# A change to a kernel

A Trainium2 kernel in raw Bass. Each change is traced through the code before it is run; then its result is given, and at the end why.

## The inputs

From the reference program:

~~~python
kernel_name = 'mk_decoder_postln_d1_seqx_r8_3fd1f5'
~~~

The reference program's inputs, by name, type and shape:

~~~text
x: float32 [16, 128, 128]
ctx_1024: float32 [16, 128, 128]
L0_attn_w_qkv: float32 [384, 128]
L0_attn_w_out: float32 [128, 128]
L0_attn_b_out: float32 [128]
L0_xattn_Wq: float32 [128, 8]
L0_xattn_bq: float32 [8]
L0_xattn_Wout: float32 [128, 128]
L0_xattn_bout: float32 [128]
L0_ffn_Wg: float32 [128, 8]
L0_ffn_bg: float32 [8]
L0_ffn_W1: float32 [8, 128, 256]
L0_ffn_b1: float32 [8, 256]
L0_ffn_W2: float32 [8, 256, 128]
L0_ffn_b2: float32 [8, 128]
L0_ffn_gamma: float32 [128]
L0_ffn_beta: float32 [128]
~~~

## The kernel

This version passes the check below. Parts that the changes do not touch are left out, as marked.

~~~python
from contextlib import ExitStack
import concourse.bass as bass
import numpy as np
from concourse import mybir
ALU = mybir.AluOpType
ACT = mybir.ActivationFunctionType
AX_X = mybir.AxisListType.X
F32 = mybir.dt.float32
BF16 = mybir.dt.bfloat16
F32R = mybir.dt.float32r
U32 = mybir.dt.uint32
P = 128
B = 16
S = P
D = P
H, HD = 16, 8
SCALE = HD ** -0.5
QUAD = 4
WIDE = 32
SLOT = 64
PIECES = 6
MROW = PIECES * HD
K_AT = H * SLOT + 2 * HD
STACK = K_AT + H * SLOT
XC = 8
NF = S // 2 + 1
TOPK = int(2 * np.log(256))
E, FF = 8, 256
CH = FF // P
NCH = E * CH
G = 4
GT = B // G
EPS = 1e-5
SELECTED = -1.0e30
WARM_UP = 7
QKV = 3 * D + 2 * XC
DEEP = 4
LOADS = ((0, 1), (1, 4), (4, 8), (8, 12), (12, 16))
TURNED_Q = 3
ROPE_DVE = 2
def constant_tables():
# ... lines 42 to 46 left out
    weight = np.where((np.arange(NF) == 0) | (np.arange(NF) == S // 2), 1.0, 2.0) / (S * B * XC)
    tables = {
# ... lines 49 to 52 left out
        "expert_no": np.tile(np.arange(E), (P, GT)),
# ... lines 54 to 65 left out
    at, cols = 0, {}
# ... lines 67 to 70 left out
def wait(eng, sem, value):
    if isinstance(value, int) and value <= 0:
        return
    eng.wait_ge(sem, value)
def build_program(nc, a, out):
    with ExitStack() as ctx:
        def sb(name, shape, dt=F32):
            return ctx.enter_context(nc.sbuf_tensor(name, shape, dt))
        def sem(name):
            return ctx.enter_context(nc.semaphore(name))
        score_pair = ctx.enter_context(nc.psum_tensor("score_pair", [P, 1024], F32))
        scoreT_pair = ctx.enter_context(nc.psum_tensor("scoreT_pair", [P, 1024], F32))
        bank = [score_pair[:, 0:512], score_pair[:, 512:1024], scoreT_pair[:, 0:512], scoreT_pair[:, 512:1024]]
        bank += [ctx.enter_context(nc.psum_tensor(f"bank{i}", [P, 512], F32)) for i in range(4, 8)]
        qkv_bank, turn_bank, pv_bank, out_bank = bank[4:8]
        hidden_bank = bank[0:4]
        expert_bank = bank[4:6] + bank[2:4]
        cols, n_cols = table_columns()
        table = sb("table", [P, n_cols])
        def tab(name, p=P):
            return table[0:p, cols[name][0]:cols[name][1]]
        ident = tab("ident")
# ... lines 93 to 99 left out
        B_OUT, GAMMA, BETA = range(3)
# ... lines 101 to 106 left out
        gate_b = sb("gate_b", [P, E])
        gate_w = sb("gate_w", [P, E])
        w1 = sb("w1", [P, E * FF])
        w1_part = sb("w1_part", [P, 2, E * FF], F32R)
        b1 = sb("b1", [P, NCH])
        w2 = sb("w2", [P, NCH, D])
        b2d = sb("b2d", [GT * E, GT, D])
        early = sb("early", [P, NCH * GT * P])
        hT = early[:, :].rearrange("p (c n) -> p c n", c=NCH)
        xT, cT = (early[:, i * B * S:(i + 1) * B * S].rearrange("p (n s) -> p n s", n=B) for i in range(2))
# ... lines 117 to 125 left out
        x_kept = qT_all[:, :, :, :].rearrange("p g c s -> p (g c s)").bitcast(F32).rearrange("p (g n d) -> p g n d", g=G, n=GT)
# ... lines 127 to 161 left out
        rs2 = sb("rs2", [P, GT])
        x2 = sb("x2", [P, GT, D])
        x2b = sb("x2b", [P, G, GT * D])
        x2T = sb("x2T", [P, GT * P])
        x2T_part = sb("x2T_part", [P, 2, GT * P], F32R)
        logit = sb("logit", [P, GT, E])
        top = sb("top", [P, GT, E])
# ... lines 169 to 174 left out
        hot = sb("hot", [P, 2, GT, E])
        hotw = sb("hotw", [P, 2, GT, E])
        gate = sb("gate", [P, G, GT * E])
        gate_now = sb("gate_now", [P, GT * E])
        gateT = sb("gateT", [GT * E, P])
        acc = x_ext[:, :, 0:D].rearrange("p (g n) d -> p g n d", g=G)
        x1b = x1_all[:, :, 0:D].rearrange("p (g n) d -> p g n d", g=G)
        vk_all = x_ext[:, :, D + XC:D + 2 * XC]
        scaled = sb("scaled", [P, 2, 2, E // 2 * D])
        four = sb("four", [P, E // 2 * D])
        two = sb("two", [P, 2, 2 * D])
        one = sb("one", [P, D])
        st3 = sb("st3", [P, GT, 6])
        mv3 = sb("mv3", [P, GT, 2])
        ve3 = sb("ve3", [P, GT])
# ... lines 190 to 197 left out
        names = """attn_w cross_w cross_b small_tables first_ident late_tables proj_w bout_in rows_ready w1_in late_w b2_blocks ident_cast apart cleared ones_ready q_tr q_T v_cleared b2_clear
# ... lines 199 to 201 left out
            x1_ready q_nat
            k_freq kf_ready q_freq spec_sum spec_part lag_ready corr_ready corr_copied topk
            expc_ready expk_ready krec_ready sel_ready circ_ready mix_ready mix_kept
            vx_ready x_out x_kept y2_sum y2_stats y2_aggr ve2_ready rs2_ready x2_ready x2b_ready x2_tr x2T_ready x2T_high x2T_low w1_high w1_low
            logit_ready route gap_ready egap_ready gate_ready gate_tr gateT_ready b2_mixed acc_ready
            hidden hT_ready experts scaled four_ready two_ready one_ready added gate_kept stored
            y3_stats y3_aggr ve3_ready rs3_ready yn_ready z_ready z_stats z_aggr ve4_ready rs4_ready
            res_ready""".split()
        s = {n: sem(n) for n in names}
# ... lines 211 to 214 left out
        def live(n):
            return 0 <= n < B
        def landed(n):
            return n // DEEP + 1
        def q_landed(n):
            return sum(i % DEEP == n % DEEP for i in range(TURNED_Q, n + 1))
# ... lines 221 to 223 left out
        def w1_quarter(i):
            return slice(i * NCH * D // 4, (i + 1) * NCH * D // 4)
        def apart(dve):
            dve.sem_inc(s["apart"], 1)
        LOGITS_AT, GAP_AT, GATE_AT, MIX_AT, NEXT_MIX_AT = 3, 5, 8, 9, 1
        ALL = slice(0, GT)
        LAST = (slice(0, GT // 2), slice(GT // 2, GT))
        block = ctx.enter_context(nc.Block())
        def load(eng, i):
            first, end = LOADS[i]
            for dst, src in ((xT, a["xT"]), (cT, a["ctxT"])):
                eng.dma_start(dst[:, first:end, :], src[first:end].rearrange("n d s -> d n s")).then_inc(s_x[i], 16)
        @block.sync
        def _(sp):
            load(sp, 0)
            load(sp, 1)
            sp.dma_start(wo[:, 0:D], a["woT"]).then_inc(s["proj_w"], 16)
            sp.dma_start(bias[:, B_OUT, :], a["b_out"].partition_broadcast(P)).then_inc(s["proj_w"], 16)
            load(sp, 2)
            def x_rows(g):
                sp.dma_start(x_ext[:, g * GT:(g + 1) * GT, 0:D], a["x"][g * GT:(g + 1) * GT].rearrange("b s d -> s b d")).then_inc(s_xn[g], 16)
# ... lines 245 to 253 left out
            def late_rows(dst, src):
                sp.dma_start(dst, src).then_inc(s["late_w"], 16)
# ... lines 256 to 272 left out
                    late_rows(gate_b[:, :], a["bg"].partition_broadcast(P))
            def b2_block(n):
                sp.wait_ge(s["b2_clear"], 1)
                sp.dma_start(b2d[n * E:(n + 1) * E, n, :], a["b2"]).then_inc(s["b2_blocks"], 16)
            def q_transpose(n):
                wait(sp, s["scoreT"], 2 * (n - DEEP + 1))
                sp.wait_ge(s["mid_copy"], n + 1)
                sp.wait_ge(s["lo"], n + 1)
                sp.dma_start_transpose(out=qT[n % DEEP][:, :, :], in_=stack[n % 2][:, 0:H * SLOT]).then_inc(s_qT[n % DEEP], 16)
            def spread_maxima(n):
                sp.wait_ge(s["m_T"], n + 1)
                for at in (MROW, SLOT + MROW):
                    rows = slice(at, at + H)
# ... lines 286 to 308 left out
            background_load(15)
            def store(g, tiles):
                sp.wait_ge(s["res_ready"], GT * g + tiles.stop)
                sp.dma_start(out[g * GT + tiles.start:g * GT + tiles.stop].rearrange("n s d -> s n d"), res[:, g, tiles, :])\
                    .then_inc(s["stored"], 16)
            for g in range(G - 1):
                store(g, ALL)
            for tiles in LAST:
                store(G - 1, tiles)
            sp.wait_ge(s["stored"], 16 * (G - 1 + len(LAST)))
        def piece(n, q_row, k_row):
            return bass.AP(stack[n % 2], q_row, [[STACK, P], [K_AT + k_row - q_row, 2], [SLOT, H], [1, HD]])
        def heads(ap):
            return ap.rearrange("p (a h d) -> p a h d", a=2, d=HD)
# ... lines 323 to 325 left out
        def maxima_columns(row):
            return bass.AP(mstack, MROW + row, [[P, P], [2, 2], [SLOT, 2], [QUAD, QUAD]])
# ... lines 328 to 366 left out
        def _(pool):
# ... lines 368 to 413 left out
                pool.tensor_copy(vx[:, g, :, :, :], src).then_inc(s["vx_ready"], 1)
# ... lines 415 to 476 left out
            def rsqrt(call, seen, tiles, aggr, mv, ve, ve_ready, rs, rs_ready):
                pool.wait_ge(s[aggr], seen)
                w = tiles.stop - tiles.start
                pool.tensor_tensor(ve[:, tiles], mv[:, tiles, 1], tab("eps")[:, 0:w], ALU.add).then_inc(s[ve_ready], 1)
                pool.wait_ge(s[ve_ready], call + 1)
                pool.tensor_tensor(rs[:, tiles], ve[:, tiles], tab("minus_half")[:, 0:w], ALU.pow)\
                    .then_inc(s[rs_ready], 1)
            def pre(g):
                rsqrt(g, GT * (g + 1), ALL, "y2_aggr", mv2, ve2, "ve2_ready", rs2, "rs2_ready")
                pool.wait_ge(s["x2_ready"], GT * (g + 1))
                pool.tensor_tensor(x2b[:, g, :].rearrange("p (n d) -> p n d", n=GT), x2[:, :, :],
                                   bias[:, BETA, :].unsqueeze(1).broadcast_to([P, GT, D]), ALU.add)\
                    .then_inc(s["x2b_ready"], 1)
            def rsqrt3(call, seen, tiles=ALL):
                rsqrt(call, seen, tiles, "y3_aggr", mv3, ve3, "ve3_ready", rs3, "rs3_ready")
            def rsqrt4(call, seen, tiles=ALL):
                rsqrt(call, seen, tiles, "z_aggr", mv4, ve4, "ve4_ready", rs4, "rs4_ready")
            def combine(g, n):
                pool.wait_ge(s["scaled"], 2 * (GT * g + n + 1))
                wait(pool, s["two_ready"], GT * g + n)
                pool.tensor_tensor(four[:, :], scaled[:, n % 2, 0, :], scaled[:, n % 2, 1, :], ALU.add)\
                    .then_inc(s["four_ready"], 1)
                pool.wait_ge(s["four_ready"], GT * g + n + 1)
                wait(pool, s["one_ready"], GT * g + n - 1)
                pool.tensor_tensor(two[:, n % 2, :], four[:, 0:2 * D], four[:, 2 * D:4 * D], ALU.add)\
                    .then_inc(s["two_ready"], 1)
            pre(0)
            pre(1)
            for n in range(GT):
                combine(0, n)
            with pool.Fori(1, G - 1) as g:
                rsqrt3(g - 1, GT * g)
                rsqrt4(g - 1, GT * g)
                pre(g + 1)
                for n in range(GT):
                    combine(g, n)
            rsqrt3(G - 2, GT * (G - 1))
            rsqrt4(G - 2, GT * (G - 1))
            for n in range(GT - 1):
                combine(G - 1, n)
            for k, tiles in enumerate(LAST):
                rsqrt3(G - 1 + k, GT * (G - 1) + tiles.stop, tiles)
                if k == 0:
                    combine(G - 1, GT - 1)
                rsqrt4(G - 1 + k, GT * (G - 1) + tiles.stop, tiles)
        @block.scalar
        def _(act):
            act.dma_start(wqkv[:, 0:3 * D], a["wqkvT"]).then_inc(s["attn_w"], 16)
# ... lines 525 to 556 left out
            def softmax_exp(n, u):
                act.wait_ge(s["scoreT"], 2 * n + u + 1)
                wait(act, s["pv"], n - 1)
                act.activation(prob[n % 2][:, 2 * u:2 * u + 2, :, :],
                               scoreT_pair[:, :].rearrange("p (i j s) -> p i j s", i=2, j=QUAD), ACT.Exp, scale=SCALE)\
                    .then_inc(s["prob_ready"], 1)
# ... lines 563 to 567 left out
            def key_spectrum():
                act.wait_ge(s["k_freq"], 1)
                spectrum = qkv_bank[0:NF, 0:2 * P].rearrange("p (a n) -> p a n", a=2)
                act.activation(kf[:, 0, :, :], spectrum, ACT.Copy).then_inc(s["kf_ready"], 1)
                act.activation(kf[:, 1, 0, :], spectrum[:, 1, :], ACT.Copy).then_inc(s["kf_ready"], 1)
                act.activation(kf[:, 1, 1, :], spectrum[:, 0, :], ACT.Copy, scale=-1.0).then_inc(s["kf_ready"], 1)
# ... lines 574 to 641 left out
            softmax_exp(15, 1)
            key_spectrum()
            act.wait_ge(s["late_w"], 16 * n_late)
            act.wait_ge(s["topk"], 2)
            act.activation(expc[:, :], corr[:, :], ACT.Exp, bias=nmax[:, :]).then_inc(s["expc_ready"], 1)
            act.wait_ge(s["topk"], 4)
            act.activation(expk[:, :], best[:, 0:TOPK], ACT.Exp, bias=nmax[:, :], accum_out=ksum[:, :])\
                .then_inc(s["expk_ready"], 1)
            def keep_x_out(g):
                act.wait_ge(s["x_out"], g + 1)
                act.activation(x_kept[:, g, :, :], bank[g].rearrange("p (n d) -> p n d", n=GT), ACT.Copy).then_inc(s["x_kept"], 1)
            def pre(g):
                act.wait_ge(s["x2_tr"], g + 1)
                act.activation(x2T_part[:, 0, :], pv_bank[:, :], ACT.Copy).then_inc(s["x2T_high"], 1)
                act.wait_ge(s["x2T_low"], g + 1)
                act.activation(x2T[:, :], pv_bank[:, :], ACT.Copy).then_inc(s["x2T_ready"], 1)
            def exp_gap(g):
                act.wait_ge(s["gap_ready"], g + 1)
                act.activation(egap[:, :], gap[:, :], ACT.Exp).then_inc(s["egap_ready"], 1)
            def gateT_copy(g):
                act.wait_ge(s["gate_tr"], g + 1)
                act.activation(gateT[:, :], out_bank[0:GT * E, 0:P], ACT.Copy).then_inc(s["gateT_ready"], 1)
            def hidden(g, first, end):
                for c in range(first, end):
                    act.wait_ge(s["hidden"], NCH * g + c + 1)
                    act.activation(hT[:, c, :], hidden_bank[c % 4][:, :], ACT.Relu, bias=b1[:, c:c + 1])\
                        .then_inc(s["hT_ready"], 1)
            def body(g):
                hidden(g, 0, NCH)
                pre(g + 1)
                exp_gap(g + 1)
                gateT_copy(g + 1)
# ... lines 674 to 681 left out
            pre(1)
            exp_gap(1)
            gateT_copy(1)
            with act.Fori(1, G - 1) as g:
                body(g)
            hidden(G - 1, 0, NCH)
        @block.tensor
        def _(pe):
# ... lines 690 to 814 left out
            def key_spectrum():
                pe.wait_ge(s["xe_ready"], B)
                pe.wait_ge(s["late_tables"], 16)
                spectrum(qkv_bank, vk_all, "k_freq")
# ... lines 819 to 930 left out
            def cross_out(g):
                pe.wait_ge(s["vx_ready"], g + 1)
                for n in range(GT):
                    mm = pe.matmul(bank[g][:, n * D:(n + 1) * D],
                                   vx[:, g, n, :, :].rearrange("p r c -> p (r c)"), mix[:, :], start=False, stop=True,
                                   skip_group_check=True)
                mm.then_inc(s["x_out"], 1)
            def x2_transpose(g):
                pe.wait_ge(s["x2_ready"], GT * (g + 1))
                wait(pe, s["x2T_ready"], g)
                for n in range(GT):
                    mm = pe.transpose(pv_bank[:, n * P:(n + 1) * P], x2[:, n, :], ident)
                mm.then_inc(s["x2_tr"], 1)
            def logits(g):
                pe.wait_ge(s["x2T_ready"], g + 1)
                wait(pe, s["acc_ready"], g)
                for n in range(GT):
                    mm = pe.matmul(out_bank[:, n * E:(n + 1) * E], x2T[:, n * P:(n + 1) * P], gate_w[:, :],
                                   start=True, stop=True)
                mm.then_inc(s["logit_ready"], 1)
            def gate_transpose(g):
                pe.wait_ge(s["gate_ready"], g + 1)
                pe.transpose(out_bank[0:GT * E, 0:P], gate_now[:, :], ident).then_inc(s["gate_tr"], 1)
            def b2_mix(g):
                pe.wait_ge(s["gateT_ready"], g + 1)
                pe.matmul(out_bank[:, :], gateT[:, :], b2d[:, :, :].rearrange("p n d -> p (n d)"),
                          start=True, stop=True).then_inc(s["b2_mixed"], 1)
            def hidden(g, first, end):
                if first == 0:
                    pe.wait_ge(s["x2T_low"], g + 1)
                for c in range(first, end):
                    if c >= 4:
                        pe.wait_ge(s["hT_ready"], NCH * g + c - 3)
                    elif c >= 2:
                        wait(pe, s["scaled"], 2 * GT * g + c - 3)
                    else:
                        wait(pe, s["hT_ready"], NCH * g)
                    for k, (w, x) in enumerate(((0, 0), (0, 1), (1, 0))):
                        mm = pe.matmul(hidden_bank[c % 4][:, :], w1_part[:, w, c * P:(c + 1) * P], x2T_part[:, x, :],
                                       start=(k == 0), stop=(k == 2))
                    mm.then_inc(s["hidden"], 1)
            def experts(g, n):
                for half in range(2):
                    k = 2 * n + half
                    wait(pe, s["scaled"], 2 * GT * g + k - 3)
                    for e4 in range(E // 2):
                        e = half * (E // 2) + e4
                        for c in range(CH):
                            f = e * CH + c
                            if n == 0:
                                pe.wait_ge(s["hT_ready"], NCH * g + f + 1)
                            mm = pe.matmul(expert_bank[k % 4][:, e4 * D:(e4 + 1) * D],
                                           hT[:, f, n * P:(n + 1) * P], w2[:, f, :],
                                           start=(c == 0), stop=(c == CH - 1))
                    mm.then_inc(s["experts"], 1)
            def tail(g, more):
                experts(g, 0)
                if more:
                    x2_transpose(g + 1)
                experts(g, 1)
                if more:
                    logits(g + 1)
                experts(g, 2)
                experts(g, 3)
                if more:
                    gate_transpose(g + 1)
            def body(g, more):
                hidden(g, 0, NEXT_MIX_AT)
                b2_mix(g)
                hidden(g, NEXT_MIX_AT, NCH)
                tail(g, more)
# ... lines 1002 to 1005 left out
            stay_busy(2, ident4)
            pe.wait_ge(s["w1_low"], 4)
            pe.wait_ge(s["y2_sum"], 1)
            pe.wait_ge(s["x_kept"], G - 1)
            hidden(0, 0, LOGITS_AT)
            logits(0)
            hidden(0, LOGITS_AT, GATE_AT)
            gate_transpose(0)
            hidden(0, GATE_AT, MIX_AT)
            pe.wait_ge(s["b2_blocks"], 16 * GT)
            b2_mix(0)
            hidden(0, MIX_AT, NCH)
            tail(0, True)
            with pe.Fori(1, G - 1) as g:
                body(g, True)
            body(G - 1, False)
        @block.vector
        def _(dve):
# ... lines 1024 to 1032 left out
            def reciprocal(n):
                dve.wait_ge(s["pv"], n + 1)
                dve.reciprocal(rden[:, :], pv_bank[:, S:2 * S]).then_inc(s["rden_ready"], 1)
# ... lines 1036 to 1222 left out
            def normalise(dst, src, mv, rs, done):
                for n in range(GT):
                    dve.tensor_scalar(dst(n), src(n), mv[:, n, 0:1], rs[:, n:n + 1], ALU.subtract, ALU.mult)\
                        .then_inc(s[done], 1)
            def pre_sums(g):
                if isinstance(g, int) and g == 0:
                    dve.wait_ge(s["x_out"], 1)
                    crossed = bank[0].rearrange("p (n d) -> p n d", n=GT)
                else:
                    dve.wait_ge(s["x_kept"], g)
                    crossed = x_kept[:, g, :, :]
                dve.tensor_tensor(y2[:, :, :], crossed, x1b[:, g, :, :], ALU.add).then_inc(s["y2_sum"], 1)
                dve.wait_ge(s["y2_sum"], g + 1)
                statistics(lambda n: y2[:, n, :], st2, "y2_stats", mv2, "y2_aggr", g)
            def pre_rows(g):
                dve.wait_ge(s["rs2_ready"], g + 1)
                wait(dve, s["x2b_ready"], g)
                wait(dve, s["acc_ready"], g)
                wait(dve, s["x2_tr"], g)
                normalise(lambda n: x2[:, n, :], lambda n: y2[:, n, :], mv2, rs2, "x2_ready")
            ROUTE = 17
            def route(g):
                dve.wait_ge(s["logit_ready"], g + 1)
                dve.tensor_tensor(logit[:, :, :], out_bank[:, 0:GT * E].rearrange("p (n e) -> p n e", n=GT),
                                  gate_b[:, :].unsqueeze(1).broadcast_to([P, GT, E]), ALU.add).then_inc(s["route"], 1)
                r = ROUTE * g
                dve.wait_ge(s["route"], r + 1)
                apart(dve)
                for n in range(GT):
                    dve.max(top[:, n, :], logit[:, n, :]).then_inc(s["route"], 1)
                dve.wait_ge(s["route"], r + 5)
                wait(dve, s["egap_ready"], g)
                dve.tensor_tensor(gap[:, :], top[:, :, 1], top[:, :, 0], ALU.subtract).then_inc(s["gap_ready"], 1)
                for n in range(GT):
                    dve.max_index(idx[:, n, :], top[:, n, :], logit[:, n, :]).then_inc(s["route"], 1)
                dve.wait_ge(s["route"], r + 9)
                dve.tensor_copy(idxf[:, :, :], idx[:, :, 0:2]).then_inc(s["route"], 1)
                dve.wait_ge(s["route"], r + 10)
                for k in range(2):
                    dve.tensor_tensor(hot[:, k, :, :], tab("expert_no").rearrange("p (n e) -> p n e", n=GT),
                                      idxf[:, :, k:k + 1].broadcast_to([P, GT, E]), ALU.is_equal).then_inc(s["route"], 1)
                dve.wait_ge(s["egap_ready"], g + 1)
                dve.tensor_scalar(den[:, :], egap[:, :], 1.0, None, ALU.add).then_inc(s["route"], 1)
                dve.wait_ge(s["route"], r + 13)
                dve.reciprocal(gw[:, 0, :], den[:, :]).then_inc(s["route"], 1)
                dve.wait_ge(s["route"], r + 14)
                dve.tensor_tensor(gw[:, 1, :], egap[:, :], gw[:, 0, :], ALU.mult).then_inc(s["route"], 1)
                dve.wait_ge(s["route"], r + 15)
                for k in range(2):
                    dve.tensor_tensor(hotw[:, k, :, :], hot[:, k, :, :],
                                      gw[:, k, :].unsqueeze(2).broadcast_to([P, GT, E]), ALU.mult).then_inc(s["route"], 1)
                dve.wait_ge(s["route"], r + 17)
                wait(dve, s["gate_tr"], g)
                dve.tensor_tensor(gate_now[:, :], hotw[:, 0, :, :].rearrange("p n e -> p (n e)"),
                                  hotw[:, 1, :, :].rearrange("p n e -> p (n e)"), ALU.add).then_inc(s["gate_ready"], 1)
                dve.wait_ge(s["gate_ready"], g + 1)
                dve.tensor_copy(gate[:, g, :], gate_now[:, :]).then_inc(s["gate_kept"], 1)
            def x2T_rest(g):
                dve.wait_ge(s["x2T_high"], g + 1)
                dve.tensor_tensor(x2T_part[:, 1, :], pv_bank[:, :], x2T_part[:, 0, :].bitcast(F32), ALU.subtract)\
                    .then_inc(s["x2T_low"], 1)
            def start_acc(g):
                dve.wait_ge(s["b2_mixed"], g + 1)
                dve.tensor_tensor(acc[:, g, :, :], out_bank[:, :].rearrange("p (n d) -> p n d", n=GT), x2[:, :, :], ALU.add)\
                    .then_inc(s["acc_ready"], 1)
            def scale(g, n):
                for half in range(2):
                    dve.wait_ge(s["experts"], 2 * (GT * g + n) + half + 1)
                    if half == 0:
                        dve.wait_ge(s["gate_kept"], g + 1)
                        wait(dve, s["four_ready"], GT * g + n - 1)
                    weight = gate[:, g, n * E + half * (E // 2):n * E + (half + 1) * (E // 2)]
                    dve.tensor_tensor(scaled[:, n % 2, half, :].rearrange("p (e d) -> p e d", d=D),
                                      expert_bank[(2 * n + half) % 4][:, :].rearrange("p (e d) -> p e d", d=D),
                                      weight.unsqueeze(2).broadcast_to([P, E // 2, D]), ALU.mult)\
                        .then_inc(s["scaled"], 1)
            def gather(g, n):
                k = GT * g + n
                dve.wait_ge(s["two_ready"], k + 1)
                wait(dve, s["added"], k)
                dve.tensor_tensor(one[:, :], two[:, n % 2, 0:D], two[:, n % 2, D:2 * D], ALU.add)\
                    .then_inc(s["one_ready"], 1)
                dve.wait_ge(s["one_ready"], k + 1)
                dve.wait_ge(s["acc_ready"], g + 1)
                dve.tensor_tensor(acc[:, g, n, :], acc[:, g, n, :], one[:, :], ALU.add).then_inc(s["added"], 1)
                dve.wait_ge(s["added"], k + 1)
                apart(dve)
                dve.bn_stats(st3[:, n, :], acc[:, g, n, :]).then_inc(s["y3_stats"], 1)
                dve.wait_ge(s["y3_stats"], k + 1)
                apart(dve)
                dve.bn_aggr(mv3[:, n, :], st3[:, n, :]).then_inc(s["y3_aggr"], 1)
            def post_sums(g, call, tiles=ALL):
                numbers = range(tiles.start, tiles.stop)
                for n in numbers:
                    dve.wait_ge(s["y3_aggr"], GT * g + n + 1)
                    dve.scalar_tensor_tensor(yn[:, n, :], acc[:, g, n, :], mv3[:, n, 0:1], bias[:, GAMMA, :],
                                             ALU.subtract, ALU.mult).then_inc(s["yn_ready"], 1)
                dve.wait_ge(s["rs3_ready"], call + 1)
                dve.wait_ge(s["x2b_ready"], g + 1)
                for n in numbers:
                    dve.wait_ge(s["yn_ready"], GT * g + n + 1)
                    dve.scalar_tensor_tensor(z[:, n, :], yn[:, n, :], rs3[:, n:n + 1], x2b[:, g, n * D:(n + 1) * D],
                                             ALU.mult, ALU.add).then_inc(s["z_ready"], 1)
                for n in numbers:
                    dve.wait_ge(s["z_ready"], GT * g + n + 1)
                    dve.bn_stats(st4[:, n, :], z[:, n, :]).then_inc(s["z_stats"], 1)
                for n in numbers:
                    dve.wait_ge(s["z_stats"], GT * g + n + 1)
                    apart(dve)
                    dve.bn_aggr(mv4[:, n, :], st4[:, n, :]).then_inc(s["z_aggr"], 1)
            def post_results(g, call, tiles=ALL):
                dve.wait_ge(s["rs4_ready"], call + 1)
                for n in range(tiles.start, tiles.stop):
                    dve.tensor_scalar(res[:, g, n, :], z[:, n, :], mv4[:, n, 0:1], rs4[:, n:n + 1],
                                      ALU.subtract, ALU.mult).then_inc(s["res_ready"], 1)
            def tail(g, more):
                scale(g, 0)
                if more:
                    x2T_rest(g + 1)
                scale(g, 1)
                gather(g, 0)
                if more:
                    route(g + 1)
                for n in range(2, GT):
                    scale(g, n)
                    gather(g, n - 1)
            pre_sums(0)
            pre_rows(0)
            x2T_rest(0)
            route(0)
            start_acc(0)
            pre_sums(1)
            pre_rows(1)
            tail(0, True)
            gather(0, GT - 1)
            with dve.Fori(1, G - 1) as g:
                start_acc(g)
                post_sums(g - 1, g - 1)
                pre_sums(g + 1)
                post_results(g - 1, g - 1)
                pre_rows(g + 1)
                tail(g, True)
                gather(g, GT - 1)
            start_acc(G - 1)
            post_sums(G - 2, G - 2)
            post_results(G - 2, G - 2)
            for n in range(GT - 1):
                scale(G - 1, n)
                if n >= 1:
                    gather(G - 1, n - 1)
            scale(G - 1, GT - 1)
            post_sums(G - 1, G - 1, LAST[0])
            gather(G - 1, GT - 2)
            gather(G - 1, GT - 1)
            post_sums(G - 1, G, LAST[1])
            post_results(G - 1, G - 1, LAST[0])
            post_results(G - 1, G, LAST[1])
def kernel(x, ctx_1024, L0_attn_w_qkv, L0_attn_w_out, L0_attn_b_out, L0_xattn_Wq, L0_xattn_bq, L0_xattn_Wout,
           L0_xattn_bout, L0_ffn_Wg, L0_ffn_bg, L0_ffn_W1, L0_ffn_b1, L0_ffn_W2, L0_ffn_b2, L0_ffn_gamma,
           L0_ffn_beta):
    import concourse.bacc as bacc
    from concourse.bass_utils import run_bass_kernel_spmd
    arrays = {
        "x": x, "xT": x.transpose(0, 2, 1), "ctxT": ctx_1024.transpose(0, 2, 1),
        "wqkvT": L0_attn_w_qkv.T, "woT": L0_attn_w_out.T, "b_out": L0_attn_b_out,
        "xwq": L0_xattn_Wq, "bq": L0_xattn_bq, "xwo": L0_xattn_Wout, "bout": L0_xattn_bout,
        "gate_w": L0_ffn_Wg, "bg": L0_ffn_bg, "w1": L0_ffn_W1, "w2": L0_ffn_W2, "b2": L0_ffn_b2,
        "b1": L0_ffn_b1.reshape(NCH, P).T, "gamma": L0_ffn_gamma, "beta": L0_ffn_beta,
        "tables": np.concatenate(list(constant_tables().values()), 1),
    }
    arrays = {name: np.ascontiguousarray(v) for name, v in arrays.items()}
    nc = bacc.Bacc("TRN2", target_bir_lowering=False, num_devices=1)
    a = {name: nc.dram_tensor(f"in_{name}", v.shape, mybir.dt.from_np(v.dtype), kind="ExternalInput").ap()
         for name, v in arrays.items()}
    out = nc.dram_tensor("out", (B, S, D), F32, kind="ExternalOutput").ap()
    build_program(nc, a, out)
    r = run_bass_kernel_spmd(nc, [{f"in_{name}": v for name, v in arrays.items()}], core_ids=[0])
    return r.results[0]["out"]
~~~

## The check

Each version is built for the chip and then run in the instruction-level simulator with its race detector on. The run must end, and the outputs must be finite and agree with the reference within bounds. A version can fail by a data race, a semaphore race, a deadlock, NaN or inf, wrong values, a read of memory that it has not written, or a refusal by the build. The simulator fills memory that was never written with NaN and refuses most reads of bytes that still belong to an earlier tile.

## Change 1, to the kernel above

~~~diff
--- before.py
+++ after.py
@@ -110,7 +110,9 @@
         w1_part = sb("w1_part", [P, 2, E * FF], F32R)
         b1 = sb("b1", [P, NCH])
         w2 = sb("w2", [P, NCH, D])
-        b2d = sb("b2d", [GT * E, GT, D])
+        b2d = sb("b2d", [3 * GT * E, GT, D])
+        b2_part = sb("b2_part", [3 * GT * E, GT, D], F32R)
+        gate_w_part = sb("gate_w_part", [P, 2, E], F32R)
         early = sb("early", [P, NCH * GT * P])
         hT = early[:, :].rearrange("p (c n) -> p c n", c=NCH)
         xT, cT = (early[:, i * B * S:(i + 1) * B * S].rearrange("p (n s) -> p n s", n=B) for i in range(2))
@@ -162,7 +164,6 @@
         rs2 = sb("rs2", [P, GT])
         x2 = sb("x2", [P, GT, D])
         x2b = sb("x2b", [P, G, GT * D])
-        x2T = sb("x2T", [P, GT * P])
         x2T_part = sb("x2T_part", [P, 2, GT * P], F32R)
         logit = sb("logit", [P, GT, E])
         top = sb("top", [P, GT, E])
@@ -175,15 +176,12 @@
         hot = sb("hot", [P, 2, GT, E])
         hotw = sb("hotw", [P, 2, GT, E])
         gate = sb("gate", [P, G, GT * E])
-        gate_now = sb("gate_now", [P, GT * E])
-        gateT = sb("gateT", [GT * E, P])
+        gate_part = sb("gate_part", [P, 3, GT * E], F32R)
+        gateT = sb("gateT", [3 * GT * E, P], F32R)
         acc = x_ext[:, :, 0:D].rearrange("p (g n) d -> p g n d", g=G)
         x1b = x1_all[:, :, 0:D].rearrange("p (g n) d -> p g n d", g=G)
         vk_all = x_ext[:, :, D + XC:D + 2 * XC]
-        scaled = sb("scaled", [P, 2, 2, E // 2 * D])
-        four = sb("four", [P, E // 2 * D])
-        two = sb("two", [P, 2, 2 * D])
-        one = sb("one", [P, D])
+        odd_sum = sb("odd_sum", [P, 2, D])
         st3 = sb("st3", [P, GT, 6])
         mv3 = sb("mv3", [P, GT, 2])
         ve3 = sb("ve3", [P, GT])
@@ -202,9 +200,9 @@
             x1_ready q_nat
             k_freq kf_ready q_freq spec_sum spec_part lag_ready corr_ready corr_copied topk
             expc_ready expk_ready krec_ready sel_ready circ_ready mix_ready mix_kept
-            vx_ready x_out x_kept y2_sum y2_stats y2_aggr ve2_ready rs2_ready x2_ready x2b_ready x2_tr x2T_ready x2T_high x2T_low w1_high w1_low
+            vx_ready x_out x_kept y2_sum y2_stats y2_aggr ve2_ready rs2_ready x2_ready x2b_ready x2_tr x2T_high x2T_low w1_high w1_low
             logit_ready route gap_ready egap_ready gate_ready gate_tr gateT_ready b2_mixed acc_ready
-            hidden hT_ready experts scaled four_ready two_ready one_ready added gate_kept stored
+            hidden hT_ready experts summed added gate_split b2_high b2_low gate_w_high gate_w_low stored
             y3_stats y3_aggr ve3_ready rs3_ready yn_ready z_ready z_stats z_aggr ve4_ready rs4_ready
             res_ready""".split()
         s = {n: sem(n) for n in names}
@@ -225,9 +223,8 @@
             return slice(i * NCH * D // 4, (i + 1) * NCH * D // 4)
         def apart(dve):
             dve.sem_inc(s["apart"], 1)
-        LOGITS_AT, GAP_AT, GATE_AT, MIX_AT, NEXT_MIX_AT = 3, 5, 8, 9, 1
+        LOGITS_AT, GAP_AT, GATE_AT, MIX_AT, NEXT_MIX_AT = 2, 4, 8, 9, 3
         ALL = slice(0, GT)
-        LAST = (slice(0, GT // 2), slice(GT // 2, GT))
         block = ctx.enter_context(nc.Block())
         def load(eng, i):
             first, end = LOADS[i]
@@ -273,7 +270,9 @@
                     late_rows(gate_b[:, :], a["bg"].partition_broadcast(P))
             def b2_block(n):
                 sp.wait_ge(s["b2_clear"], 1)
-                sp.dma_start(b2d[n * E:(n + 1) * E, n, :], a["b2"]).then_inc(s["b2_blocks"], 16)
+                for i in range(3):
+                    at = i * GT * E + n * E
+                    sp.dma_start(b2d[at:at + E, n, :], a["b2"]).then_inc(s["b2_blocks"], 16)
             def q_transpose(n):
                 wait(sp, s["scoreT"], 2 * (n - DEEP + 1))
                 sp.wait_ge(s["mid_copy"], n + 1)
@@ -313,9 +312,9 @@
                     .then_inc(s["stored"], 16)
             for g in range(G - 1):
                 store(g, ALL)
-            for tiles in LAST:
-                store(G - 1, tiles)
-            sp.wait_ge(s["stored"], 16 * (G - 1 + len(LAST)))
+            for n in range(GT):
+                store(G - 1, slice(n, n + 1))
+            sp.wait_ge(s["stored"], 16 * (G - 1 + GT))
         def piece(n, q_row, k_row):
             return bass.AP(stack[n % 2], q_row, [[STACK, P], [K_AT + k_row - q_row, 2], [SLOT, H], [1, HD]])
         def heads(ap):
@@ -491,34 +490,38 @@
                 rsqrt(call, seen, tiles, "y3_aggr", mv3, ve3, "ve3_ready", rs3, "rs3_ready")
             def rsqrt4(call, seen, tiles=ALL):
                 rsqrt(call, seen, tiles, "z_aggr", mv4, ve4, "ve4_ready", rs4, "rs4_ready")
-            def combine(g, n):
-                pool.wait_ge(s["scaled"], 2 * (GT * g + n + 1))
-                wait(pool, s["two_ready"], GT * g + n)
-                pool.tensor_tensor(four[:, :], scaled[:, n % 2, 0, :], scaled[:, n % 2, 1, :], ALU.add)\
-                    .then_inc(s["four_ready"], 1)
-                pool.wait_ge(s["four_ready"], GT * g + n + 1)
-                wait(pool, s["one_ready"], GT * g + n - 1)
-                pool.tensor_tensor(two[:, n % 2, :], four[:, 0:2 * D], four[:, 2 * D:4 * D], ALU.add)\
-                    .then_inc(s["two_ready"], 1)
+            def b2_rest():
+                pool.wait_ge(s["b2_high"], 1)
+                pool.wait_ge(s["x2b_ready"], 1)
+                low = slice(2 * GT * E, 3 * GT * E)
+                pool.tensor_tensor(b2_part[low, :, :], b2d[low, :, :], b2_part[low, :, :].bitcast(F32), ALU.subtract).then_inc(s["b2_low"], 1)
+            def gate_w_rest():
+                pool.wait_ge(s["gate_w_high"], 1)
+                pool.tensor_tensor(gate_w_part[:, 1, :], gate_w[:, :], gate_w_part[:, 0, :].bitcast(F32), ALU.subtract)\
+                    .then_inc(s["gate_w_low"], 1)
+            gate_w_rest()
             pre(0)
+            b2_rest()
+            pool.wait_ge(s["b2_low"], 1)
             pre(1)
-            for n in range(GT):
-                combine(0, n)
-            with pool.Fori(1, G - 1) as g:
+            for g in range(1, G - 1):
                 rsqrt3(g - 1, GT * g)
                 rsqrt4(g - 1, GT * g)
                 pre(g + 1)
-                for n in range(GT):
-                    combine(g, n)
             rsqrt3(G - 2, GT * (G - 1))
             rsqrt4(G - 2, GT * (G - 1))
-            for n in range(GT - 1):
-                combine(G - 1, n)
-            for k, tiles in enumerate(LAST):
-                rsqrt3(G - 1 + k, GT * (G - 1) + tiles.stop, tiles)
-                if k == 0:
-                    combine(G - 1, GT - 1)
-                rsqrt4(G - 1 + k, GT * (G - 1) + tiles.stop, tiles)
+            def rows3(n):
+                rsqrt3(G - 1 + n, GT * (G - 1) + n + 1, slice(n, n + 1))
+            def rows4(n):
+                rsqrt4(G - 1 + n, GT * (G - 1) + n + 1, slice(n, n + 1))
+            rows3(0)
+            rows3(1)
+            rows4(0)
+            rows3(2)
+            rows4(1)
+            rows3(3)
+            rows4(2)
+            rows4(3)
         @block.scalar
         def _(act):
             act.dma_start(wqkv[:, 0:3 * D], a["wqkvT"]).then_inc(s["attn_w"], 16)
@@ -642,6 +645,9 @@
             softmax_exp(15, 1)
             key_spectrum()
             act.wait_ge(s["late_w"], 16 * n_late)
+            act.activation(gate_w_part[:, 0, :], gate_w[:, :], ACT.Copy).then_inc(s["gate_w_high"], 1)
+            act.wait_ge(s["b2_blocks"], 16 * 3 * GT)
+            act.activation(b2_part[:, :, :], b2d[:, :, :], ACT.Copy).then_inc(s["b2_high"], 1)
             act.wait_ge(s["topk"], 2)
             act.activation(expc[:, :], corr[:, :], ACT.Exp, bias=nmax[:, :]).then_inc(s["expc_ready"], 1)
             act.wait_ge(s["topk"], 4)
@@ -653,14 +659,12 @@
             def pre(g):
                 act.wait_ge(s["x2_tr"], g + 1)
                 act.activation(x2T_part[:, 0, :], pv_bank[:, :], ACT.Copy).then_inc(s["x2T_high"], 1)
-                act.wait_ge(s["x2T_low"], g + 1)
-                act.activation(x2T[:, :], pv_bank[:, :], ACT.Copy).then_inc(s["x2T_ready"], 1)
             def exp_gap(g):
                 act.wait_ge(s["gap_ready"], g + 1)
                 act.activation(egap[:, :], gap[:, :], ACT.Exp).then_inc(s["egap_ready"], 1)
             def gateT_copy(g):
                 act.wait_ge(s["gate_tr"], g + 1)
-                act.activation(gateT[:, :], out_bank[0:GT * E, 0:P], ACT.Copy).then_inc(s["gateT_ready"], 1)
+                act.activation(gateT[:, :], out_bank[0:3 * GT * E, 0:P], ACT.Copy).then_inc(s["gateT_ready"], 1)
             def hidden(g, first, end):
                 for c in range(first, end):
                     act.wait_ge(s["hidden"], NCH * g + c + 1)
@@ -682,7 +686,7 @@
             pre(1)
             exp_gap(1)
             gateT_copy(1)
-            with act.Fori(1, G - 1) as g:
+            for g in range(1, G - 1):
                 body(g)
             hidden(G - 1, 0, NCH)
         @block.tensor
@@ -937,23 +941,28 @@
                 mm.then_inc(s["x_out"], 1)
             def x2_transpose(g):
                 pe.wait_ge(s["x2_ready"], GT * (g + 1))
-                wait(pe, s["x2T_ready"], g)
+                wait(pe, s["x2T_low"], g)
                 for n in range(GT):
                     mm = pe.transpose(pv_bank[:, n * P:(n + 1) * P], x2[:, n, :], ident)
                 mm.then_inc(s["x2_tr"], 1)
             def logits(g):
-                pe.wait_ge(s["x2T_ready"], g + 1)
+                pe.wait_ge(s["x2T_low"], g + 1)
+                if g == 0:
+                    pe.wait_ge(s["gate_w_low"], 1)
                 wait(pe, s["acc_ready"], g)
                 for n in range(GT):
-                    mm = pe.matmul(out_bank[:, n * E:(n + 1) * E], x2T[:, n * P:(n + 1) * P], gate_w[:, :],
-                                   start=True, stop=True)
+                    dst = out_bank[:, 2 * n * E:2 * (n + 1) * E]
+                    pe.matmul(dst, x2T_part[:, 0, n * P:(n + 1) * P], gate_w_part[:, :, :].rearrange("p k e -> p (k e)"),
+                              start=True, stop=False, skip_group_check=True)
+                    mm = pe.matmul(dst[:, 0:E], x2T_part[:, 1, n * P:(n + 1) * P], gate_w_part[:, 0, :],
+                                   start=False, stop=True, skip_group_check=True)
                 mm.then_inc(s["logit_ready"], 1)
             def gate_transpose(g):
-                pe.wait_ge(s["gate_ready"], g + 1)
-                pe.transpose(out_bank[0:GT * E, 0:P], gate_now[:, :], ident).then_inc(s["gate_tr"], 1)
+                pe.wait_ge(s["gate_split"], 2 * (g + 1))
+                pe.transpose(out_bank[0:3 * GT * E, 0:P], gate_part[:, :, :].rearrange("p k c -> p (k c)").bitcast(F32), ident).then_inc(s["gate_tr"], 1)
             def b2_mix(g):
                 pe.wait_ge(s["gateT_ready"], g + 1)
-                pe.matmul(out_bank[:, :], gateT[:, :], b2d[:, :, :].rearrange("p n d -> p (n d)"),
+                pe.matmul(out_bank[:, :], gateT[:, :], b2_part[:, :, :].rearrange("p n d -> p (n d)"),
                           start=True, stop=True).then_inc(s["b2_mixed"], 1)
             def hidden(g, first, end):
                 if first == 0:
@@ -962,7 +971,7 @@
                     if c >= 4:
                         pe.wait_ge(s["hT_ready"], NCH * g + c - 3)
                     elif c >= 2:
-                        wait(pe, s["scaled"], 2 * GT * g + c - 3)
+                        wait(pe, s["summed"], 4 * (2 * GT * g + c - 3))
                     else:
                         wait(pe, s["hT_ready"], NCH * g)
                     for k, (w, x) in enumerate(((0, 0), (0, 1), (1, 0))):
@@ -972,7 +981,7 @@
             def experts(g, n):
                 for half in range(2):
                     k = 2 * n + half
-                    wait(pe, s["scaled"], 2 * GT * g + k - 3)
+                    wait(pe, s["summed"], 4 * (2 * GT * g + k - 3))
                     for e4 in range(E // 2):
                         e = half * (E // 2) + e4
                         for c in range(CH):
@@ -1012,11 +1021,11 @@
             hidden(0, LOGITS_AT, GATE_AT)
             gate_transpose(0)
             hidden(0, GATE_AT, MIX_AT)
-            pe.wait_ge(s["b2_blocks"], 16 * GT)
+            pe.wait_ge(s["b2_low"], 1)
             b2_mix(0)
             hidden(0, MIX_AT, NCH)
             tail(0, True)
-            with pe.Fori(1, G - 1) as g:
+            for g in range(1, G - 1):
                 body(g, True)
             body(G - 1, False)
         @block.vector
@@ -1240,43 +1249,48 @@
                 wait(dve, s["acc_ready"], g)
                 wait(dve, s["x2_tr"], g)
                 normalise(lambda n: x2[:, n, :], lambda n: y2[:, n, :], mv2, rs2, "x2_ready")
-            ROUTE = 17
+            ROUTE = 18
             def route(g):
                 dve.wait_ge(s["logit_ready"], g + 1)
-                dve.tensor_tensor(logit[:, :, :], out_bank[:, 0:GT * E].rearrange("p (n e) -> p n e", n=GT),
-                                  gate_b[:, :].unsqueeze(1).broadcast_to([P, GT, E]), ALU.add).then_inc(s["route"], 1)
                 r = ROUTE * g
+                parts = out_bank[:, 0:2 * GT * E].rearrange("p (n k e) -> p n k e", n=GT, k=2)
+                dve.tensor_tensor(logit[:, :, :], parts[:, :, 0, :], gate_b[:, :].unsqueeze(1).broadcast_to([P, GT, E]), ALU.add)\
+                    .then_inc(s["route"], 1)
                 dve.wait_ge(s["route"], r + 1)
+                dve.tensor_tensor(logit[:, :, :], logit[:, :, :], parts[:, :, 1, :], ALU.add).then_inc(s["route"], 1)
+                dve.wait_ge(s["route"], r + 2)
                 apart(dve)
                 for n in range(GT):
                     dve.max(top[:, n, :], logit[:, n, :]).then_inc(s["route"], 1)
-                dve.wait_ge(s["route"], r + 5)
+                dve.wait_ge(s["route"], r + 6)
                 wait(dve, s["egap_ready"], g)
                 dve.tensor_tensor(gap[:, :], top[:, :, 1], top[:, :, 0], ALU.subtract).then_inc(s["gap_ready"], 1)
                 for n in range(GT):
                     dve.max_index(idx[:, n, :], top[:, n, :], logit[:, n, :]).then_inc(s["route"], 1)
-                dve.wait_ge(s["route"], r + 9)
+                dve.wait_ge(s["route"], r + 10)
                 dve.tensor_copy(idxf[:, :, :], idx[:, :, 0:2]).then_inc(s["route"], 1)
-                dve.wait_ge(s["route"], r + 10)
+                dve.wait_ge(s["route"], r + 11)
                 for k in range(2):
                     dve.tensor_tensor(hot[:, k, :, :], tab("expert_no").rearrange("p (n e) -> p n e", n=GT),
                                       idxf[:, :, k:k + 1].broadcast_to([P, GT, E]), ALU.is_equal).then_inc(s["route"], 1)
                 dve.wait_ge(s["egap_ready"], g + 1)
                 dve.tensor_scalar(den[:, :], egap[:, :], 1.0, None, ALU.add).then_inc(s["route"], 1)
-                dve.wait_ge(s["route"], r + 13)
+                dve.wait_ge(s["route"], r + 14)
                 dve.reciprocal(gw[:, 0, :], den[:, :]).then_inc(s["route"], 1)
-                dve.wait_ge(s["route"], r + 14)
+                dve.wait_ge(s["route"], r + 15)
                 dve.tensor_tensor(gw[:, 1, :], egap[:, :], gw[:, 0, :], ALU.mult).then_inc(s["route"], 1)
-                dve.wait_ge(s["route"], r + 15)
+                dve.wait_ge(s["route"], r + 16)
                 for k in range(2):
                     dve.tensor_tensor(hotw[:, k, :, :], hot[:, k, :, :],
                                       gw[:, k, :].unsqueeze(2).broadcast_to([P, GT, E]), ALU.mult).then_inc(s["route"], 1)
-                dve.wait_ge(s["route"], r + 17)
-                wait(dve, s["gate_tr"], g)
-                dve.tensor_tensor(gate_now[:, :], hotw[:, 0, :, :].rearrange("p n e -> p (n e)"),
+                dve.wait_ge(s["route"], r + 18)
+                dve.tensor_tensor(gate[:, g, :], hotw[:, 0, :, :].rearrange("p n e -> p (n e)"),
                                   hotw[:, 1, :, :].rearrange("p n e -> p (n e)"), ALU.add).then_inc(s["gate_ready"], 1)
                 dve.wait_ge(s["gate_ready"], g + 1)
-                dve.tensor_copy(gate[:, g, :], gate_now[:, :]).then_inc(s["gate_kept"], 1)
+                wait(dve, s["gate_tr"], g)
+                dve.tensor_copy(gate_part[:, 0:3:2, :], gate[:, g, :].unsqueeze(1).broadcast_to([P, 2, GT * E])).then_inc(s["gate_split"], 1)
+                dve.wait_ge(s["gate_split"], 2 * g + 1)
+                dve.tensor_tensor(gate_part[:, 1, :], gate[:, g, :], gate_part[:, 0, :].bitcast(F32), ALU.subtract).then_inc(s["gate_split"], 1)
             def x2T_rest(g):
                 dve.wait_ge(s["x2T_high"], g + 1)
                 dve.tensor_tensor(x2T_part[:, 1, :], pv_bank[:, :], x2T_part[:, 0, :].bitcast(F32), ALU.subtract)\
@@ -1285,26 +1299,29 @@
                 dve.wait_ge(s["b2_mixed"], g + 1)
                 dve.tensor_tensor(acc[:, g, :, :], out_bank[:, :].rearrange("p (n d) -> p n d", n=GT), x2[:, :, :], ALU.add)\
                     .then_inc(s["acc_ready"], 1)
-            def scale(g, n):
-                for half in range(2):
-                    dve.wait_ge(s["experts"], 2 * (GT * g + n) + half + 1)
-                    if half == 0:
-                        dve.wait_ge(s["gate_kept"], g + 1)
-                        wait(dve, s["four_ready"], GT * g + n - 1)
-                    weight = gate[:, g, n * E + half * (E // 2):n * E + (half + 1) * (E // 2)]
-                    dve.tensor_tensor(scaled[:, n % 2, half, :].rearrange("p (e d) -> p e d", d=D),
-                                      expert_bank[(2 * n + half) % 4][:, :].rearrange("p (e d) -> p e d", d=D),
-                                      weight.unsqueeze(2).broadcast_to([P, E // 2, D]), ALU.mult)\
-                        .then_inc(s["scaled"], 1)
+            def weigh(g, n):
+                k = GT * g + n
+                for e in range(E):
+                    if e % (E // 2) == 0:
+                        dve.wait_ge(s["experts"], 2 * k + e // (E // 2) + 1)
+                    if e == 0:
+                        dve.wait_ge(s["gate_ready"], g + 1)
+                        dve.wait_ge(s["acc_ready"], g + 1)
+                    if e == 1:
+                        wait(dve, s["added"], k - 1)
+                    if e >= 2:
+                        dve.wait_ge(s["summed"], E * k + e - 1)
+                    product = expert_bank[(2 * n + e // (E // 2)) % 4][:, e % (E // 2) * D:(e % (E // 2) + 1) * D]
+                    weight = gate[:, g, n * E + e:n * E + e + 1]
+                    total = acc[:, g, n, :] if e % 2 == 0 else odd_sum[:, n % 2, :]
+                    if e == 1:
+                        dve.tensor_scalar(total, product, weight, None, ALU.mult).then_inc(s["summed"], 1)
+                    else:
+                        dve.scalar_tensor_tensor(total, product, weight, total, ALU.mult, ALU.add).then_inc(s["summed"], 1)
             def gather(g, n):
                 k = GT * g + n
-                dve.wait_ge(s["two_ready"], k + 1)
-                wait(dve, s["added"], k)
-                dve.tensor_tensor(one[:, :], two[:, n % 2, 0:D], two[:, n % 2, D:2 * D], ALU.add)\
-                    .then_inc(s["one_ready"], 1)
-                dve.wait_ge(s["one_ready"], k + 1)
-                dve.wait_ge(s["acc_ready"], g + 1)
-                dve.tensor_tensor(acc[:, g, n, :], acc[:, g, n, :], one[:, :], ALU.add).then_inc(s["added"], 1)
+                dve.wait_ge(s["summed"], E * (k + 1))
+                dve.tensor_tensor(acc[:, g, n, :], acc[:, g, n, :], odd_sum[:, n % 2, :], ALU.add).then_inc(s["added"], 1)
                 dve.wait_ge(s["added"], k + 1)
                 apart(dve)
                 dve.bn_stats(st3[:, n, :], acc[:, g, n, :]).then_inc(s["y3_stats"], 1)
@@ -1335,17 +1352,16 @@
                 for n in range(tiles.start, tiles.stop):
                     dve.tensor_scalar(res[:, g, n, :], z[:, n, :], mv4[:, n, 0:1], rs4[:, n:n + 1],
                                       ALU.subtract, ALU.mult).then_inc(s["res_ready"], 1)
-            def tail(g, more):
-                scale(g, 0)
-                if more:
-                    x2T_rest(g + 1)
-                scale(g, 1)
+            def tail(g):
+                weigh(g, 0)
+                x2T_rest(g + 1)
+                weigh(g, 1)
                 gather(g, 0)
-                if more:
-                    route(g + 1)
+                route(g + 1)
                 for n in range(2, GT):
-                    scale(g, n)
+                    weigh(g, n)
                     gather(g, n - 1)
+                gather(g, GT - 1)
             pre_sums(0)
             pre_rows(0)
             x2T_rest(0)
@@ -1353,30 +1369,37 @@
             start_acc(0)
             pre_sums(1)
             pre_rows(1)
-            tail(0, True)
-            gather(0, GT - 1)
-            with dve.Fori(1, G - 1) as g:
+            tail(0)
+            for g in range(1, G - 1):
                 start_acc(g)
                 post_sums(g - 1, g - 1)
                 pre_sums(g + 1)
                 post_results(g - 1, g - 1)
                 pre_rows(g + 1)
-                tail(g, True)
-                gather(g, GT - 1)
+                tail(g)
+            def last_sums(n):
+                post_sums(G - 1, G - 1 + n, slice(n, n + 1))
+            def last_results(n):
+                post_results(G - 1, G - 1 + n, slice(n, n + 1))
             start_acc(G - 1)
             post_sums(G - 2, G - 2)
             post_results(G - 2, G - 2)
-            for n in range(GT - 1):
-                scale(G - 1, n)
-                if n >= 1:
-                    gather(G - 1, n - 1)
-            scale(G - 1, GT - 1)
-            post_sums(G - 1, G - 1, LAST[0])
-            gather(G - 1, GT - 2)
-            gather(G - 1, GT - 1)
-            post_sums(G - 1, G, LAST[1])
-            post_results(G - 1, G - 1, LAST[0])
-            post_results(G - 1, G, LAST[1])
+            weigh(G - 1, 0)
+            gather(G - 1, 0)
+            weigh(G - 1, 1)
+            gather(G - 1, 1)
+            last_sums(0)
+            weigh(G - 1, 2)
+            gather(G - 1, 2)
+            last_results(0)
+            last_sums(1)
+            weigh(G - 1, 3)
+            gather(G - 1, 3)
+            last_sums(2)
+            last_sums(3)
+            last_results(1)
+            last_results(2)
+            last_results(3)
 def kernel(x, ctx_1024, L0_attn_w_qkv, L0_attn_w_out, L0_attn_b_out, L0_xattn_Wq, L0_xattn_bq, L0_xattn_Wout,
            L0_xattn_bout, L0_ffn_Wg, L0_ffn_bg, L0_ffn_W1, L0_ffn_b1, L0_ffn_W2, L0_ffn_b2, L0_ffn_gamma,
            L0_ffn_beta):
~~~

### Trace

1. The hunks, in order.
 - Buffers: b2d grows to 96 partitions. New: b2_part [96,4,128] F32R, gate_w_part, gate_part, gateT [96,128] F32R, odd_sum. Removed: x2T, gate_now, scaled, four, two, one.
 - Semaphores: x2T_ready, scaled, four_ready, two_ready, one_ready, gate_kept go; summed, gate_split, b2_high, b2_low, gate_w_high, gate_w_low come.
 - LOGITS_AT..NEXT_MIX_AT become 2, 4, 8, 9, 3; LAST goes.
 - SP: three b2 loads per block; per-tile final stores.
 - Pool: combine goes; gate_w_rest and b2_rest come; last-group calls become per tile.
 - ACT: two rounding copies; second pv_bank copy removed; gateT_copy covers 96 rows.
 - PE: logits in F32R pairs, 96-row gate transpose, F32R b2_mix, waits on summed.
 - DVE: route has 18 steps; weigh replaces scale; new tail and end. All Fori loops become Python ranges.

2. Space and counts. Freed per partition: 8192+2048+2048+512+2048+128 bytes, plus the old 512-byte gateT. Added: 2048+64+384+1024, plus a new 512-byte gateT. Use shrinks. Six semaphores replace six.

3. b2 path. `at = i * GT * E + n * E` gives rows 0..95, 12 DMAs, total 192; ACT waits `16 * 3 * GT` = 192, the full total, so no partial count is used. Who writes the off-diagonal elements? The DMAs follow `sp.wait_ge(s["b2_clear"], 1)`; the clear itself is left out, so whether it spans all 96 rows rests on an unseen line. ACT then writes all of b2_part; Pool after b2_high rewrites rows 64..95 as b2d minus the high part. PE waits b2_low, whose chain includes b2_high. The operands are SBUF, legal for Pool.

4. Does the gate layout match it? gate_part slots 0 and 2 hold the high part and slot 1 the low part. The transposed rows give high*high, low*high and high*low. The formula is right. `gate_part[:, 1, :]` reads slot 0 after `gate_split >= 2g+1`; PE waits `2 * (g + 1)`. Overwriting waits `gate_tr >= g`, so the previous transpose has read it. gateT is rewritten after gate_tr g+1, behind b2_mix(g) on PE, where the Trainium skill's TensorE page says matmuls complete in program order.

5. Logits. For n, dst is columns 16n..16n+15. The first matmul has start=True and writes high*[w_high|w_low]; the second adds low*w_high to the first 8 columns. Could the next n's start spoil it? The PSUM page of the Trainium skill says first_mm clears bits of the whole bank, not data; pair n is finished before n+1 starts, so no later addition needs the cleared bits. Route adds `parts[:, :, 0, :]`, the bias, then `parts[:, :, 1, :]` after r+1. One PSUM input each. Sums are complete.

6. gate_w_part: ACT writes slot 0 after late_w, and the old logits also reached gate_w through ACT behind that wait. Pool writes slot 1 after gate_w_high; `if g == 0: pe.wait_ge(s["gate_w_low"], 1)` guards both. x2T_low g+1 follows x2T_high on DVE, so both x2T parts are written. Overwriting x2T_part for g+1 needs x2_tr g+2 in ACT's `pre(g+1)`, which is behind logits(g+1) and hidden(g+1) on PE. pv_bank's two readers are both before x2T_low, which x2_transpose waits on.

7. Route count: 1, 2, four max to 6, four max_index to 10, copy 11, hot 13, den 14, gw 15 and 16, hotw 18. Waits r+2, 6, 10, 11, 14, 15, 16, 18 agree; ROUTE = 18.

8. Weigh, k=0: e=0 adds into acc after acc_ready 1; e=1 starts odd_sum[0]; e=2 waits summed 1, e=3 waits 2, up to e=7 waits 6. Each wait covers e-2, the previous writer of the same total. For k=6, e=1 waits added 5, so gather of k=4, same slot, has read odd_sum[0]. For k=15, added 14 covers k=13. gather waits 8(k+1). Do same-engine reads rely on queue order? No: each has a completion wait. Each `scalar_tensor_tensor` has one PSUM tensor and one SBUF tensor, all from partition 0.

9. PSUM reuse. Experts chunk k waits `4 * (2 * GT * g + k - 3)`: four increments per chunk, so chunk k-4 is fully read. For hidden c=2, g=1: 4*7=28 covers chunks 0..6, the last bank-2 chunk being 6; c=3: 32 covers chunk 7. Banks 0 and 1 wait hT_ready. Experts in banks 2 and 3 begin at n=1, after all 16 hT waits.

10. Could the new constants deadlock? PE runs hidden 0..1, logits, 2..7, gate transpose, 8, b2_mix, 9..15. c=7 needs hT 4. ACT's matching first-group lines are left out; splits at GAP_AT and GATE_AT would supply 4 before exp_gap and 8 before gateT_copy. In later groups b2_mix(g) after c=2 waits only for weigh(g-1,3)'s first half, and DVE reaches that before start_acc(g). No cycle in printed lines.

11. ACT's new early b2_blocks wait: SP issues all loads before the stores, and `background_load(15)` precedes them. Its body is left out; nothing printed makes b2 loads need topk results.

12. Final group. DVE: gather 0, 1, sums 0, gather 2, results 0, sums 1, gather 3, sums 2, 3, results 1, 2, 3. Pool: 3(0), 3(1), 4(0), 3(2), 4(1), 3(3), 4(2), 4(3). Sums 0 needs rs3 4: y3_aggr 13 is present. Results 0 needs rs4 4, behind rows3(1), whose y3_aggr 14 came from gather 1. Sums 2 needs rs3 6, behind rows4(0). Sums 3 needs rs3 7, behind rows4(1), whose z_aggr 14 came from sums 1. Every wait is met. Calls number 3..6, after three earlier calls, so call+1 matches.

13. Removed waits. The Pool pre(g+1) no longer follows combine; rs2 is rewritten only after y2_aggr of g+1, which DVE emits after pre_rows(g) has read it, while x2 is guarded by x2b_ready. mv3 is rewritten only after rs3_ready was waited in post_sums. Stores wait 12+n+1; final total 16*7 matches seven DMAs.

14. Forecast. No printed line yields a fault. The riskiest new access is odd_sum reused by parity, closed by `wait(dve, s["added"], k - 1)`. The remaining doubt is the unseen b2 clear and the left-out ACT interleaving. The version should pass.

Verdict before the run: it passes the check (chance of passing: 83 in 100).

### Result

The version passed the check. It also gave the right result on a Trainium2 chip.

## Why change 1 passed

A near version failed with a data race:

~~~text
RaceCondition: Serialization hazard (Pool instruction with Q7 core 4 reading SBUF partitions 64-79 then Pool instruction with Q7 core 0 reading SBUF partitions 64-79): the earlier instruction is Pool instruction #176 and engine Pool is only synchronized with Pool instructions through #175 when the current instruction issues; two Q7 cores both reading, or both writing, the same 16 SBUF partitions at the same time can corrupt data and hang the Pool engine (seen on trn2 hardware). Make the Pool engine wait for the earlier instruction's completion before it issues the current one.
Earlier instruction:
[cut]
~~~

From that version to this one:

~~~diff
--- before.py
+++ after.py
@@ -493,4 +493,5 @@
             def b2_rest():
                 pool.wait_ge(s["b2_high"], 1)
+                pool.wait_ge(s["x2b_ready"], 1)
                 low = slice(2 * GT * E, 3 * GT * E)
                 pool.tensor_tensor(b2_part[low, :, :], b2d[low, :, :], b2_part[low, :, :].bitcast(F32), ALU.subtract).then_inc(s["b2_low"], 1)
@@ -502,4 +503,5 @@
             pre(0)
             b2_rest()
+            pool.wait_ge(s["b2_low"], 1)
             pre(1)
             for g in range(1, G - 1):
~~~

The easiest place to break was the one new Pool instruction that does not start at partition 0. `low = slice(2 * GT * E, 3 * GT * E)` is rows 64 to 95, and Q7 cores are counted from an operand's start, so core 0 reads 64-79 there. In its neighbours, `pre(0)` and `pre(1)`, operands span 128 partitions from 0, and core 4 reads 64-79.

Without waits the two cores can read those partitions at once. Queue order does not prevent this: each core starts the next instruction when its own share is done.

The near version lacked `pool.wait_ge(s["x2b_ready"], 1)`. Its message names core 4, then core 0, on 64-79. Pool instruction #176 is likely the `x2b` add ending `pre(0)`. Synchronization through #175 fits: the preceding `x2_ready` wait implies that the `rs2` pow completed.

The added wait orders that add before `b2_rest`. `pool.wait_ge(s["b2_low"], 1)` orders the reverse pair directly. The `y2_aggr` wait opening `pre(1)` already implies that order: DVE reaches `pre_sums(1)` only after `start_acc(0)`, whose `b2_mixed` wait needs `b2_mix(0)`, and PE waits for `b2_low` before `b2_mix(0)`. Each wait alone: not run.

The rule that decides, two cores reading or writing the same 16 partitions at once, comes from the message. The GPSIMD page adds that consecutive Pool instructions are no barrier between cores.

The trace in hindsight. The forecast was right, but the trace never met the real risk: step 3 checked the Pool operands only as "SBUF, legal for Pool" and did not compare core maps, and step 14 named `odd_sum` instead.

Step 6 is false: "behind logits(g+1) and hidden(g+1)". `x2_tr` g+2 comes from `x2_transpose(g+1)` in `tail(g)`, behind `logits(g)` and `hidden(g)`. Step 4 has a like slip: "after gate_tr g+1, behind b2_mix(g)". `gate_tr` g+1 comes from `gate_transpose(g)`, which for g of 1 or more is in `tail(g-1)`, behind `b2_mix(g-1)`, the last reader of the old `gateT`.

Step 10 is false: "waits only for weigh(g-1,3)'s first half". `b2_mix` also waits `gateT_ready` g+1, and `hidden` waits `x2T_low` and `hT_ready`.

Steps 3, 10 and 11 rested on left-out lines: the b2 clear, ACT's first-group splits, and SP's load order. The pass settles these for the simulator, and the correct chip run supports them.

To carry over. When a change adds a Pool compute instruction whose operand starts at a partition other than 0, map its cores from that start and check for completion waits against the Pool instructions before and after it.
